# A change to a kernel

A Trainium2 kernel in Tile. Each change is traced through the code before it is run; then its result is given, and at the end why.

## The inputs

From the reference program:

~~~python
kernel_name = 'mk_adj_preln_d2_adj_256_1b63d0'
def setup_inputs(seed: int = 0):
    np.random.seed(seed)
    _w = jnp.asarray
    def _rec_inputs():
        import jax
        import jax.numpy as jnp
        _gk = jax.random.key(seed)
        x = -0.000929 + 1 * jax.random.normal(jax.random.fold_in(_gk, 1), (16, 1024, 256), jnp.float32)
        _w = (1.0 + jnp.arange(1024, dtype=jnp.float32)) ** -0.5
        _w = _w / _w.mean()
        _pij = jnp.clip(0.03125 * _w[:, None] * _w[None, :], 0.0, 1.0)
        _a = jax.random.uniform(jax.random.fold_in(_gk, 2), (16, 1024, 1024)) < _pij
        adj = _a.astype(jnp.int32)
        return x, adj
    x, adj = _rec_inputs()
    def _L0_gnn_setup():
        import jax, jax.numpy as jnp
        import numpy as np
        B, N, E, H = (2, 2048, 256, 4)
        DK = E // H
        key = jax.random.key(seed)
        ks = jax.random.split(key, 7)
        xav = lambda k, shape, fan_in, fan_out: jax.random.uniform(k, shape, minval=-1.0, maxval=1.0, dtype=jnp.float32) * np.sqrt(6.0 / (fan_in + fan_out))
        return {'node_embeddings': jax.random.normal(ks[0], (B, N, E), dtype=jnp.float32), 'adjacency_matrices': jax.random.randint(ks[1], (B, N, N), 0, 2, dtype=jnp.int32), 'Wq': xav(ks[2], (H, E, DK), E, DK), 'Wk': xav(ks[3], (H, E, DK), E, DK), 'Wv': xav(ks[4], (H, E, DK), E, DK), 'Wo': xav(ks[5], (E, E), E, E), 'bo': jnp.zeros((E,), dtype=jnp.float32)}
    _L0_gnn_all = _L0_gnn_setup()
    _L0_gnn_in = {k: v for k, v in _L0_gnn_all.items() if k in ('Wq', 'Wk', 'Wv', 'Wo', 'bo', )}
    del _L0_gnn_all
    def _L1_gnn_setup():
        import math
        import jax, jax.numpy as jnp
        import numpy as np
        B, N, E, H = (1, 4096, 256, 8)
        D = E // H
        key = jax.random.key(seed)
        ks = jax.random.split(key, 10)
        s = 1.0 / math.sqrt(E)
        return {'x': jax.random.normal(ks[0], (B, N, E), dtype=jnp.float32), 'adjacency': jax.random.randint(ks[1], (B, N, N), 0, 2, dtype=jnp.int32), 'Wq': jax.random.normal(ks[2], (E, E), dtype=jnp.float32) * s, 'bq': jnp.zeros((E,), dtype=jnp.float32), 'Wk': jax.random.normal(ks[3], (E, E), dtype=jnp.float32) * s, 'bk': jnp.zeros((E,), dtype=jnp.float32), 'Wv': jax.random.normal(ks[4], (E, E), dtype=jnp.float32) * s, 'bv': jnp.zeros((E,), dtype=jnp.float32), 'Wo': jax.random.normal(ks[5], (E, E), dtype=jnp.float32) * s, 'bo': jnp.zeros((E,), dtype=jnp.float32)}
    _L1_gnn_all = _L1_gnn_setup()
    _L1_gnn_in = {k: v for k, v in _L1_gnn_all.items() if k in ('Wq', 'bq', 'Wk', 'bk', 'Wv', 'bv', 'Wo', 'bo', )}
    del _L1_gnn_all
    return {
        "x": x,
        "adj": adj,
        "L0_gnn_Wq": _L0_gnn_in["Wq"],
        "L0_gnn_Wk": _L0_gnn_in["Wk"],
        "L0_gnn_Wv": _L0_gnn_in["Wv"],
        "L0_gnn_Wo": _L0_gnn_in["Wo"],
        "L0_gnn_bo": _L0_gnn_in["bo"],
        "L1_gnn_Wq": _L1_gnn_in["Wq"],
        "L1_gnn_bq": _L1_gnn_in["bq"],
        "L1_gnn_Wk": _L1_gnn_in["Wk"],
        "L1_gnn_bk": _L1_gnn_in["bk"],
        "L1_gnn_Wv": _L1_gnn_in["Wv"],
        "L1_gnn_bv": _L1_gnn_in["bv"],
        "L1_gnn_Wo": _L1_gnn_in["Wo"],
        "L1_gnn_bo": _L1_gnn_in["bo"],
    }
~~~

## The kernel

This version passes the check below.

~~~python
import math
from contextlib import ExitStack
import concourse.bass as bass
import concourse.tile as tile
from concourse import mybir
from concourse.bass import ts
from concourse.masks import make_identity
from concourse._compat import with_exitstack
F32 = mybir.dt.float32
BF16 = mybir.dt.bfloat16
I32 = mybir.dt.int32
F8 = mybir.dt.float8e4
AF = mybir.ActivationFunctionType
ALU = mybir.AluOpType
PSUM = bass.MemoryType.PSUM
P = 128
EPS = 1e-5
HEADS = (4, 8)
LEAD = 2
LARGE = ("k", "q", "values", "end_half")
COUNTS = ("count", "count_added")
SUM_MIN, SUM_MAX = 1e-15, 1e15
BIG = 1e20
MASKED = 1e30
MIN_INIT = 1e28
class Weights:
    pass
def load_weights(nc, const, a):
    w, loads = Weights(), []
    def mat(src, name):
        t = const.tile([P, 2, 256], F32, tag=name, name=name)
        loads.append((t, src.rearrange("(c p) f -> p c f", p=P)))
        return t
    def row(src, name):
        t = const.tile([P, 256], F32, tag=name, name=name)
        loads.append((t, src.partition_broadcast(P)))
        return t
    def col(src, name):
        t = const.tile([P, 2], F32, tag=name, name=name)
        loads.append((t, src.rearrange("(c p) -> p c", p=P)))
        return t
    w.k, w.q, w.v, w.o = [], [], [], []
    def mats(layer):
        for kind, of in (("k", w.k), ("q", w.q), ("v", w.v), ("o", w.o)):
            of.append(mat(a[f"w{kind}{layer}"], f"w{kind}{layer}"))
    mats(0)
    w.bo = [row(a["bo0"], "bo0"), row(a["bo1"], "bo1")]
    w.bq = col(a["bq1"], "bq1")
    w.bk = col(a["bk1"], "bk1")
    w.bv = col(a["bv1"], "bv1")
    mats(1)
    w.ident = const.tile([P, P], F32, tag="ident", name="ident")
    make_identity(nc, w.ident)
    w.ones = const.tile([P, 64], F32, tag="ones", name="ones")
    nc.gpsimd.memset(w.ones, 1.0)
    w.mhalf = const.tile([P, 4], F32, tag="mhalf", name="mhalf")
    nc.gpsimd.memset(w.mhalf, -0.5)
    return w, loads
def fast_program(ctx, tc, a, w, loads, chk):
    nc = tc.nc
    x, adj, out = a["x"], a["adj"], a["out"]
    B, N, E = x.shape
    NT = N // P
    QH = N // 512
    xp = ctx.enter_context(tc.tile_pool(name="xp", bufs=3))
    adjp = ctx.enter_context(tc.tile_pool(name="adjp", bufs=1))
    actp = ctx.enter_context(tc.tile_pool(name="actp", bufs=2))
    work = ctx.enter_context(tc.tile_pool(name="work", bufs=2))
    pp = ctx.enter_context(tc.tile_pool(name="pp", bufs=2))
    small = ctx.enter_context(tc.tile_pool(name="small", bufs=2))
    ps_s = ctx.enter_context(tc.tile_pool(name="ps_s", bufs=3, space=PSUM))
    ps_o = ctx.enter_context(tc.tile_pool(name="ps_o", bufs=1, space=PSUM))
    dram = ctx.enter_context(
        tc.tile_pool(name="dram", bufs=4, space=bass.MemoryType.DRAM)
    )
    nc.vector.memset(chk, 1.0)
    nc.scalar.activation(chk, chk, AF.Identity)
    def psum_pair(name):
        return ps_s.tile([P, 2, 512], F32, tag="ps_s", name=name)
    xs = {}
    def open_x(b, half):
        t = xp.tile([P, 4, E], F32, tag=f"x{half}", name=f"x_{b}_{half}")
        nc.sync.dma_start(t, x[b, ts(half, 512), :].rearrange("(t p) e -> p t e", p=P))
        xs[b, half] = t
    class Mask:
        def __init__(self, b):
            self.b, self.src, self.flipped, self.m = b, {}, {}, {}
        def load(self, t, at=None):
            if at is None:
                at = adjp.tile([P, N], BF16, tag="adj", name=f"adj_{self.b}_{t}")
            self.src[t] = at
            nc.gpsimd.dma_start(at, adj[self.b, ts(t, P), :])
        def flip(self, t, to=None):
            if to is None:
                to = adjp.tile([P, NT, P], BF16, tag="adjT", name=f"adjT_{self.b}_{t}")
            self.flipped[t] = to
            nc.sync.dma_start_transpose(to, self.src.pop(t))
        def put(self, t):
            qh = t // 4
            if t % 4 == 0:
                self.m[qh] = actp.tile(
                    [P, NT, 512], F8, tag="mask", bufs=5, name=f"mask_{self.b}_{qh}"
                )
            nc.scalar.activation(
                self.m[qh][:, :, ts(t % 4, P)], self.flipped.pop(t), AF.Identity,
                bias=w.mhalf[:, 0:1], saturate=False,
            )
        def second(self, u):
            m = self.m[u // 4][:, ts(u % 4, 2), :]
            nc.vector.tensor_scalar(
                m, m, -0.5, 0.5, op0=ALU.not_equal, op1=ALU.subtract, saturate=False
            )
    class Inputs:
        def __init__(self, b, layer):
            self.b, self.layer, self.n = b, layer, f"{b}_{layer}"
            self.hn, self.hT, self.mv, self.rstd, self.shift = {}, {}, {}, {}, {}
            self.qT = {}
        def stats(self, half, tiles=range(4)):
            n = f"{self.n}_{half}"
            if 0 in tiles:
                self.mv[half] = small.tile([P, 4, 2], F32, tag="mv", name=f"mv_{n}")
            mv = self.mv[half]
            for i in tiles:
                stats = small.tile(
                    [P, nc.vector.BN_STATS_DIM], F32, tag="stats", bufs=1, name=f"st_{n}_{i}"
                )
                nc.vector.bn_stats(stats, xs[self.b, half][:, i, :])
                nc.vector.bn_aggr(mv[:, i, :], stats)
            if 3 in tiles:
                ve = small.tile([P, 4], F32, bufs=1, tag="ve", name=f"ve_{n}")
                nc.gpsimd.tensor_scalar_add(ve, mv[:, :, 1], EPS)
                self.rstd[half] = small.tile([P, 4], F32, tag="rstd", bufs=3, name=f"rstd_{n}")
                nc.gpsimd.tensor_tensor(self.rstd[half], ve, w.mhalf, ALU.pow)
                less = small.tile([P, 4], F32, bufs=1, tag="less", name=f"less_{n}")
                nc.gpsimd.tensor_scalar_mul(less, mv[:, :, 0], -1.0)
                self.shift[half] = small.tile([P, 4], F32, tag="shift", bufs=3, name=f"shift_{n}")
                nc.gpsimd.tensor_mul(self.shift[half], less, self.rstd[half])
        def norm(self, half, tiles=range(4)):
            n = f"{self.n}_{half}"
            if 0 in tiles:
                self.hn[half] = work.tile([P, 4, E], F32, tag="hn", bufs=1, name=f"hn_{n}")
            for i in tiles:
                nc.scalar.activation(
                    self.hn[half][:, i, :], xs[self.b, half][:, i, :], AF.Relu,
                    bias=self.shift[half][:, i : i + 1], scale=self.rstd[half][:, i : i + 1],
                )
        def add_bias(self, half):
            rows = xs[self.b, half]
            nc.gpsimd.dma_start(
                rows, w.bo[self.layer].unsqueeze(1).to_broadcast([P, 4, E]), accum_op=ALU.add
            )
        def turn(self, half):
            hn = self.hn.pop(half)
            self.hT[half] = actp.tile([P, 2, 512], F32, tag="hT", name=f"hT_{self.n}_{half}")
            pt = psum_pair(f"ph_{self.n}_{half}")
            for c in range(2):
                for i in range(4):
                    nc.tensor.transpose(pt[:, c, ts(i, P)], hn[:, i, ts(c, P)], w.ident)
            nc.scalar.copy(self.hT[half], pt)
        def kq(self, half, is_q):
            if half == 0 and not is_q:
                self.kT = actp.tile([P, 2, N], F32, tag="kT", name=f"kT_{self.n}")
                self.v = actp.tile([P, NT, E], F32, tag="v", name=f"v_{self.n}")
            if is_q:
                to = self.qT[half] = actp.tile(
                    [P, 2, 512], F32, tag="qT", bufs=3, name=f"qT_{self.n}_{half}"
                )
            else:
                to = self.kT[:, :, ts(half, 512)]
            wt = w.q if is_q else w.k
            pq = psum_pair(f"pq_{self.n}_{half}_{int(is_q)}")
            for m in range(2):
                for c in range(2):
                    nc.tensor.matmul(
                        pq[:, m, :], wt[self.layer][:, c, ts(m, P)], self.hT[half][:, c, :],
                        start=(c == 0), stop=(c == 1),
                    )
            if self.layer == 0:
                if is_q:
                    nc.vector.tensor_copy(to, pq)
                else:
                    nc.scalar.copy(to, pq)
            else:
                for m in range(2):
                    if is_q:
                        nc.vector.tensor_scalar_add(to[:, m, :], pq[:, m, :], w.bq[:, m : m + 1])
                    else:
                        nc.scalar.activation(
                            to[:, m, :], pq[:, m, :], AF.Identity, bias=w.bk[:, m : m + 1]
                        )
        def test(self):
            for k in range(self.sums.shape[1] // 32):
                for bound, op in ((SUM_MIN, ALU.is_ge), (SUM_MAX, ALU.is_le)):
                    nc.vector.scalar_tensor_tensor(
                        out=chk, in0=self.sums[:, ts(k, 32)], scalar=bound, in1=chk,
                        op0=op, op1=ALU.mult,
                    )
        def k(self, half):
            self.kq(half, False)
        def q(self, half):
            self.kq(half, True)
        def values(self, half):
            pv = psum_pair(f"pv_{self.n}_{half}").rearrange("p a (t e) -> p (a t) e", e=E)
            for i in range(4):
                for c in range(2):
                    nc.tensor.matmul(
                        pv[:, i, :], self.hT[half][:, c, ts(i, P)], w.v[self.layer][:, c, :],
                        start=(c == 0), stop=(c == 1),
                    )
            nc.scalar.copy(self.v[:, ts(half, 4), :], pv)
    class Step:
        pass
    class Group:
        def __init__(self, inp, mask, qh, g, half):
            self.inp, self.mask, self.qh, self.g, self.half = inp, mask, qh, g, half
            self.layer = inp.layer
            self.D = E // HEADS[self.layer]
            self.per = P // self.D
            self.scale = 1.0 / math.sqrt(self.D)
            self.n = f"{inp.n}_{qh}_{g}"
            self.n_f = self.per * 512 // P
            self.last = qh == QH - 1 and g == 1
            self.hurry = False
            self.brief, self.pairs = self.last, False
        def steps(self):
            n_j = NT if self.layer else NT // 2
            for j in range(n_j):
                st = Step()
                st.gr, st.j, st.n, st.last = self, j, f"{self.n}_{j}", j == n_j - 1
                yield st
        def count(self, p, start, stop):
            if start:
                self.s = ps_o.tile([P, 512], F32, tag="pz", name=f"pz_{self.n}")
            for r in range(self.per):
                nc.tensor.matmul(
                    self.s[r * self.D : (r + 1) * self.D, :], w.ones[:, : self.D], p[:, r, :],
                    start=start, stop=stop,
                )
        def count_added(self):
            self.count(self.t, True, True)
        def copy_out(self):
            if self.g == 0:
                self.half.cat = work.tile([P, 2, 512], F32, tag="cat", name=f"cat_{self.n}")
            nc.scalar.copy(self.half.cat[:, self.g, :], self.o)
        def lanes(self, t):
            return t.rearrange("r (c f) -> (r c) f", f=self.n_f)
        def spread(self):
            s = work.tile([P, 512], F32, tag="s", bufs=1, name=f"s_{self.n}")
            nc.scalar.copy(s, self.s)
            inp, k = self.inp, 2 * self.qh + self.g
            if k == 0:
                pool, tag = small, f"sums{self.layer}"
                if self.layer and inp.b == B - 1:
                    pool, tag = adjp, "adj"
                inp.sums = pool.tile(
                    [P, 4 * self.n_f], F32, tag=tag, bufs=1, name=f"sums_{inp.n}"
                )
            self.sn = inp.sums[:, k * self.n_f : (k + 1) * self.n_f]
            lanes = P // self.per
            for r in range(self.per):
                nc.sync.dma_start(
                    self.sn[r * lanes : (r + 1) * lanes, :],
                    s[r * self.D : r * self.D + 1, :].rearrange("r (c f) -> r c f", f=self.n_f),
                )
        def invert(self):
            vn = small.tile([P, self.n_f], F32, tag="vn", bufs=1, name=f"vn_{self.n}")
            nc.vector.reciprocal(vn, self.sn)
            vd = dram.tile([self.per, 512], F32, tag=f"vd{self.layer}", name=f"vd_{self.n}")
            nc.sync.dma_start(self.lanes(vd), vn)
            self.inv = work.tile([P, 512], F32, tag="inv", bufs=1, name=f"inv_{self.n}")
            for r in range(self.per):
                nc.sync.dma_start(
                    self.inv[r * self.D : (r + 1) * self.D, :], vd[r].partition_broadcast(self.D)
                )
        def normalize(self):
            o = self.half.cat[:, self.g, :]
            nc.gpsimd.tensor_mul(o, o, self.inv)
        def finish(self):
            inp, qh = self.inp, self.qh
            inv = work.tile([P, 512], F32, tag="inv", bufs=1, name=f"inv_{self.n}")
            py = psum_pair(f"py_{self.n}").rearrange("p a (t e) -> p (a t) e", e=E)
            rows, cat = xs[inp.b, qh], self.half.cat
            dst = out[inp.b, ts(qh, 512), :].rearrange("(t p) e -> p t e", p=P)
            for h in range(2):
                q = ts(h, 256)
                nc.vector.reciprocal(inv[:, q], self.s[:, q])
                nc.vector.tensor_mul(cat[:, self.g, q], cat[:, self.g, q], inv[:, q])
                for i in (2 * h, 2 * h + 1):
                    for c in range(2):
                        nc.tensor.matmul(
                            py[:, i, :], cat[:, c, ts(i, P)], w.o[self.layer][:, c, :],
                            start=(c == 0), stop=(c == 1),
                        )
            for h in range(2):
                t = ts(h, 2)
                nc.vector.tensor_add(rows[:, t, :], py[:, t, :], rows[:, t, :])
                nc.sync.dma_start(dst[:, t, :], rows[:, t, :])
        def end_half(self):
            inp, qh = self.inp, self.qh
            py = psum_pair(f"py_{self.n}").rearrange("p a (t e) -> p (a t) e", e=E)
            for i in range(4):
                for c in range(2):
                    nc.tensor.matmul(
                        py[:, i, :], self.half.cat[:, c, ts(i, P)], w.o[self.layer][:, c, :],
                        start=(c == 0), stop=(c == 1),
                    )
            rows = xs[inp.b, qh]
            nc.vector.tensor_add(rows, py, rows)
            if self.layer:
                nc.sync.dma_start(
                    out[inp.b, ts(qh, 512), :].rearrange("(t p) e -> p t e", p=P), rows
                )
    def scores(st):
        gr = st.gr
        D = gr.D
        st.ps = [psum_pair(f"ps_{st.n}_{i}") for i in range(2)]
        st.blocks = []
        for i in range(4):
            r, kt = (i, st.j) if gr.layer else (i % 2, 2 * st.j + i // 2)
            st.blocks.append((r, kt))
            nc.tensor.matmul(
                st.ps[i // 2][:, i % 2, :],
                gr.inp.kT[r * D : (r + 1) * D, gr.g, ts(kt, P)],
                gr.inp.qT[gr.qh][r * D : (r + 1) * D, gr.g, :],
                start=True, stop=True,
            )
    def exponentials(st, between):
        gr = st.gr
        odd = st.j % 2
        st.p = pp.tile([P, 4, 512], F32, tag=f"p{odd}", bufs=2 if odd else 7, name=f"p_{st.n}")
        for i in range(2):
            half = st.p[:, ts(i, 2), :]
            kt = st.blocks[2 * i][1]
            nc.vector.scalar_tensor_tensor(
                out=half,
                in0=gr.mask.m[gr.qh][:, kt, :].unsqueeze(1).to_broadcast([P, 2, 512]),
                scalar=BIG, in1=st.ps[i], op0=ALU.mult, op1=ALU.min,
            )
            nc.scalar.activation(half, half, AF.Exp, scale=gr.scale)
            if i == 0:
                for f in between:
                    f()
    def weigh(st):
        gr = st.gr
        D = gr.D
        if st.j == 0:
            gr.o = ps_o.tile([P, 512], F32, tag="po", name=f"po_{gr.n}")
        for i, (r, kt) in enumerate(st.blocks):
            h = gr.g * gr.per + r
            nc.tensor.matmul(
                gr.o[r * D : (r + 1) * D, :], gr.inp.v[:, kt, h * D : (h + 1) * D],
                st.p[:, i, :], start=(kt == 0), stop=(kt == NT - 1),
            )
    def add_tiles(one, two):
        a, b = one.p[:, 0:2, :], one.p[:, 2:4, :]
        nc.vector.tensor_add(a, a, b)
        engine = nc.vector if one.j else nc.gpsimd
        engine.tensor_add(b, two.p[:, 0:2, :], two.p[:, 2:4, :])
        nc.gpsimd.tensor_add(a, a, b)
        if one.j:
            nc.gpsimd.tensor_add(a, a, one.gr.t)
        one.gr.t = a
    def layer_steps(inp, mask):
        steps = []
        for qh in range(QH):
            half = Step()
            for g in range(2):
                steps += Group(inp, mask, qh, g, half).steps()
        return steps
    class Stream:
        def __init__(self, steps):
            self.steps, self.due = steps, {}
        def large(self, i):
            return any(
                f.__name__ in LARGE for f, _ in self.due.get(i, [])
            )
        def later(self, i, f, *args):
            self.due.setdefault(i, []).append((f, args))
        def rank(self, entry):
            return entry[0].__name__ in ("turn", *LARGE)
        def run(self):
            steps = self.steps
            n = len(steps)
            waiting = []
            for i in range(n + LEAD):
                now = steps[i] if i < n else None
                if i >= LEAD:
                    waiting.append(steps[i - LEAD])
                if now:
                    scores(now)
                copies = []
                if i % 2 or not self.large(i):
                    for st in waiting:
                        weigh(st)
                    for st in waiting:
                        if st.gr.layer:
                            self.count_steps(i, st)
                        if st.last:
                            copies.append(st.gr.copy_out)
                            self.end_group(i, st.gr)
                    waiting = []
                due = self.due.pop(i, [])
                for f, args in due:
                    if f.__name__ in COUNTS:
                        f(*args)
                if now:
                    exponentials(now, copies)
                else:
                    for f in copies:
                        f()
                if i % 2 and 3 <= i <= n and steps[i - 2].gr.layer == 0:
                    add_tiles(steps[i - 3], steps[i - 2])
                for f, args in sorted(due, key=self.rank):
                    if f.__name__ not in COUNTS:
                        f(*args)
            while self.due:
                for f, args in self.due.pop(min(self.due)):
                    f(*args)
        def accumulate(self, one, two):
            nc.gpsimd.dma_start(one, two, accum_op=ALU.add)
        def count_steps(self, i, st):
            gr, j = st.gr, st.j
            if gr.hurry and j >= NT - 2:
                if st.last:
                    self.counted(i, gr)
                gr.count(st.p, False, st.last)
            elif j % 2:
                one = self.steps[i - LEAD - 1].p
                if not (gr.brief or gr.pairs) and j == 7:
                    self.accumulate(gr.two, gr.one)
                nc.gpsimd.tensor_add(one, one, st.p)
                if gr.pairs:
                    self.later(i + 2, gr.count, one, j == 1, st.last)
                elif j == 1:
                    gr.one = one
                elif j == 3:
                    self.accumulate(one, gr.one)
                    gr.one = one
                    if gr.brief:
                        self.later(i + 8, gr.count, one, True, False)
                elif gr.brief:
                    self.later(i + (6 if j == 5 else 4), gr.count, one, False, st.last)
                elif j == 5:
                    gr.two = one
                else:
                    self.later(i + 3, self.accumulate, one, gr.two)
                    self.later(i + 8, gr.count, one, True, True)
        def counted(self, i, gr):
            for entry in [e for e in self.due.get(i, []) if e[0] == gr.count]:
                self.due[i].remove(entry)
                gr.count(*entry[1])
        def end_group(self, i, gr):
            if gr.hurry:
                for f in (gr.spread, gr.finish, gr.inp.test):
                    self.later(i, f)
                return
            if gr.layer == 0:
                self.later(i + 4, gr.count_added)
                at = 4, 6, 8, 11
            else:
                at = (8, 12, 17, 19) if gr.qh == 0 else (8, 11, 14)
                if gr.pairs:
                    at = 2, 5, 7, 9
                elif gr.brief:
                    at = 4, 7, 9, 11
            for k, f in zip(at, (gr.spread, gr.invert, gr.normalize)):
                self.later(i + k, f)
            if gr.last:
                k = 7 if gr.layer or gr.inp.b == 0 else 37
                self.later(i + k if gr.inp.b + gr.layer < B - 1 else len(self.steps) + 2, gr.inp.test)
            if gr.g == 1:
                self.later(i + at[3], gr.end_half)
    def open_w(n):
        for _ in range(n):
            t, src = loads.pop(0)
            nc.sync.dma_start(t, src)
    masks = [Mask(b) for b in range(B)]
    inputs = [[Inputs(b, layer) for b in range(B)] for layer in range(2)]
    mask, inp = masks[0], inputs[0][0]
    open_x(0, 0)
    stage = [pp.tile([P, 4, N], BF16, tag="p0", bufs=7, name=f"adj_0{i}") for i in range(2)]
    stage_t = pp.tile([P, 4, NT, P], BF16, tag="p1", bufs=2, name="adjT_0")
    def load(u):
        masks[0].load(u, stage[u // 4][:, u % 4, :])
    open_w(3)
    open_x(0, 1)
    inp.stats(0)
    load(0)
    load(1)
    inp.norm(0)
    inp.stats(1)
    load(2)
    load(3)
    inp.turn(0)
    def flip(u):
        to = stage[0][:, u % 4, :].rearrange("p (t q) -> p t q", q=P)
        masks[0].flip(u, stage_t[:, u, :, :] if u < 4 else to)
    flip(0)
    flip(1)
    open_w(1)
    inp.k(0)
    inp.norm(1)
    for u in range(4, NT):
        load(u)
    inp.q(0)
    inp.turn(1)
    mask.put(0)
    mask.put(1)
    inp.values(0)
    flip(2)
    open_x(1, 0)
    flip(3)
    open_w(5)
    open_x(1, 1)
    inp.k(1)
    mask.put(2)
    mask.put(3)
    inp.q(1)
    inp.values(1)
    open_w(len(loads))
    for half in range(QH):
        inp.add_bias(half)
    def bias_of_v():
        pb = psum_pair("pb")[:, 0, :E]
        for c in range(2):
            nc.tensor.matmul(
                pb, w.bv[:, c : c + 1].to_broadcast([P, P]), w.o[1][:, c, :],
                start=(c == 0), stop=(c == 1),
            )
        nc.vector.tensor_add(w.bo[1], pb, w.bo[1])
    steps = layer_steps(inputs[0][0], masks[0])
    first, second = {0: 0}, {}
    for b in range(B):
        if b + 1 < B:
            first[b + 1] = len(steps)
            steps += layer_steps(inputs[0][b + 1], masks[b + 1])
        second[b] = len(steps)
        steps += layer_steps(inputs[1][b], masks[b])
    for st in steps[-4 * NT :]:
        st.gr.pairs = True
    steps[-1].gr.hurry = True
    stream = Stream(steps)
    later = stream.later
    def norms(inp, half, *at):
        for i, f in zip(at, (inp.stats, inp.stats, inp.norm, inp.norm)):
            later(i, f, half, (0, 1) if i in (at[0], at[2]) else (2, 3))
        later(at[3] + 1, inp.add_bias, half)
    def half_inputs(inp, half, *at):
        for i, f in zip(at, (inp.turn, inp.k, inp.q, inp.values)):
            later(i, f, half)
    for u in range(4, NT):
        later((u - 4) // 2, flip, u)
        later(u - 1, mask.put, u)
    for t in range(NT):
        i = 6 + 2 * t
        later(i - 3, masks[1].load, t)
        later(i - 2, masks[1].flip, t)
        later(i, masks[1].put, t)
    later(9, bias_of_v)
    norms(inputs[0][1], 0, 2, 3, 5, 6)
    half_inputs(inputs[0][1], 0, 7, 8, 10, 12)
    norms(inputs[0][1], 1, 6, 7, 9, 10)
    half_inputs(inputs[0][1], 1, 13, 14, 20, 16)
    for b in range(B - 1):
        mine, a, c = inputs[1][b], first[b + 1], second[b]
        if b == 0:
            norms(mine, 0, a + 5, a + 6, a + 8, a + 9)
            half_inputs(mine, 0, a + 11, a + 12, a + 14, a + 14)
            norms(mine, 1, a + 13, a + 14, a + 15, c)
            half_inputs(mine, 1, c + 1, c + 3, c + 6, c + 4)
        else:
            norms(mine, 0, a - 20, a - 19, a - 16, a - 15)
            half_inputs(mine, 0, a - 13, a, a + 2, a + 8)
            norms(mine, 1, a - 14, a - 10, a - 8, a - 6)
            half_inputs(mine, 1, a - 1, c, c + 6, c + 2)
        for i, u in zip((0, 2, 4, 6, 8, 10, 12, 13), range(NT)):
            later(a + i, masks[b].second, u)
        if b + 2 < B:
            other, mask = inputs[0][b + 2], masks[b + 2]
            later(a + 5, open_x, b + 2, 0)
            later(a + 13, open_x, b + 2, 1)
            if b == 0:
                norms(other, 0, a + 14, a + 15, c + 2, c + 3)
                half_inputs(other, 0, c + 5, c + 8, c + 16, c + 18)
                norms(other, 1, c + 3, c + 4, c + 6, c + 7)
                half_inputs(other, 1, c + 11, c + 22, c + 26, c + 30)
            else:
                norms(other, 0, a + 10, a + 12, a + 13, a + 15)
                half_inputs(other, 0, c + 1, c + 8, c + 16, c + 18)
                norms(other, 1, c, c + 4, c + 5, c + 6)
                half_inputs(other, 1, c + 9, c + 22, c + 26, c + 30)
            for i, t in zip((7, 12, 17, 22, 33, 37, 41, 45), range(NT)):
                later(a + i - 5 + (t > 4), mask.load, t)
                later(a + i - 2, mask.flip, t)
                later(a + i, mask.put, t)
        else:
            last, e = inputs[1][b + 1], c + 32
            norms(last, 0, c + 5, c + 6, c + 8, c + 9)
            half_inputs(last, 0, c + 11, c + 14, c + 16, c + 20)
            norms(last, 1, c + 13, c + 14, c + 16, c + 17)
            half_inputs(last, 1, c + 19, c + 24, e + 6, e + 4)
            for u in range(NT):
                later(c + 8 + 2 * u, masks[b + 1].second, u)
    stream.run()
def verdict(ctx, tc, w, chk):
    nc = tc.nc
    work = ctx.enter_context(tc.tile_pool(name="vwork", bufs=1))
    ps = ctx.enter_context(tc.tile_pool(name="vps", bufs=1, space=PSUM))
    row = work.tile([P, 1], F32, tag="row", name="row")
    nc.vector.tensor_reduce(row, chk, mybir.AxisListType.X, ALU.min)
    tot = ps.tile([1, 1], F32, tag="tot", name="tot")
    nc.tensor.matmul(tot, row, w.ones[:, 0:1], start=True, stop=True)
    bad = work.tile([1, 1], I32, tag="bad", name="bad")
    nc.vector.tensor_scalar(bad, tot, -1.0, float(P), op0=ALU.mult, op1=ALU.add)
    return bad
def careful_program(ctx, tc, a, w):
    nc = tc.nc
    x, adj, out = a["x"], a["adj"], a["out"]
    B, N, E = x.shape
    NT = N // P
    actp = ctx.enter_context(tc.tile_pool(name="cact", bufs=1))
    work = ctx.enter_context(tc.tile_pool(name="cwork", bufs=2))
    small = ctx.enter_context(tc.tile_pool(name="csmall", bufs=4))
    ps_s = ctx.enter_context(tc.tile_pool(name="cps_s", bufs=2, space=PSUM))
    ps_t = ctx.enter_context(tc.tile_pool(name="cps_t", bufs=2, space=PSUM))
    ps_o = ctx.enter_context(tc.tile_pool(name="cps_o", bufs=1, space=PSUM))
    def layer_of(b, layer, xt):
        H = HEADS[layer]
        D = E // H
        per = P // D
        scale = 1.0 / math.sqrt(D)
        hT = actp.tile([P, 2, N], F32, tag="hT", name=f"c_hT_{layer}")
        qT = actp.tile([P, 2, N], F32, tag="qT", name=f"c_qT_{layer}")
        kT = actp.tile([P, 2, N], F32, tag="kT", name=f"c_kT_{layer}")
        v = actp.tile([P, NT, E], F32, tag="v", name=f"c_v_{layer}")
        for t in range(NT):
            n = f"c_{layer}_{t}"
            stats = small.tile([P, nc.vector.BN_STATS_DIM], F32, tag="stats", name=f"st_{n}")
            nc.vector.bn_stats(stats, xt[:, t, :])
            mv = small.tile([P, 2], F32, tag="mv", name=f"mv_{n}")
            nc.vector.bn_aggr(mv, stats)
            ve = small.tile([P, 1], F32, tag="ve", name=f"ve_{n}")
            nc.vector.tensor_scalar_add(ve, mv[:, 1:2], EPS)
            rstd = small.tile([P, 1], F32, tag="rstd", name=f"rstd_{n}")
            nc.gpsimd.tensor_tensor(rstd, ve, w.mhalf[:, 0:1], ALU.pow)
            hn = work.tile([P, E], F32, tag="hn", name=f"hn_{n}")
            nc.vector.tensor_scalar(
                hn, xt[:, t, :], mv[:, 0:1], rstd, op0=ALU.subtract, op1=ALU.mult
            )
            pt = ps_t.tile([P, 2, P], F32, tag="t", name=f"pht_{n}")
            for c in range(2):
                nc.tensor.transpose(pt[:, c, :], hn[:, ts(c, P)], w.ident)
            nc.vector.tensor_scalar_max(hT[:, :, ts(t, P)], pt, 0.0)
        for t in range(NT):
            pv = ps_t.tile([P, E], F32, tag="t", name=f"c_pv_{layer}_{t}")
            for c in range(2):
                nc.tensor.matmul(
                    pv, hT[:, c, ts(t, P)], w.v[layer][:, c, :], start=(c == 0), stop=(c == 1)
                )
            nc.scalar.copy(v[:, t, :], pv)
        for half in range(N // 512):
            for m in range(2):
                for wt, dst in ((w.k[layer], kT), (w.q[layer], qT)):
                    is_q = dst is qT
                    pq = ps_t.tile(
                        [P, 512], F32, tag="t", name=f"c_pq_{layer}_{half}_{m}_{int(is_q)}"
                    )
                    for c in range(2):
                        nc.tensor.matmul(
                            pq, wt[:, c, ts(m, P)], hT[:, c, ts(half, 512)],
                            start=(c == 0), stop=(c == 1),
                        )
                    to = dst[:, m, ts(half, 512)]
                    if layer == 0:
                        nc.vector.tensor_scalar_mul(to, pq, -1.0 if is_q else 1.0)
                    elif is_q:
                        nc.vector.tensor_scalar(
                            to, pq, w.bq[:, m : m + 1], -1.0, op0=ALU.add, op1=ALU.mult
                        )
                    else:
                        nc.vector.tensor_scalar_add(to, pq, w.bk[:, m : m + 1])
        for t in range(NT):
            n = f"c_{layer}_{t}"
            ad = work.tile([P, N], I32, tag="ad", name=f"ad_{n}")
            nc.sync.dma_start(ad, adj[b, ts(t, P), :])
            mask = work.tile([P, N], F32, tag="mask", name=f"mask_{n}")
            nc.gpsimd.tensor_scalar(
                mask, ad, 0.0, MASKED,
                op0=ALU.is_le if layer == 0 else ALU.is_equal, op1=ALU.mult,
            )
            low = small.tile([P, H], F32, tag="low", name=f"low_{n}")
            tot = small.tile([P, H], F32, tag="tot", name=f"tot_{n}")
            o = ps_o.tile([P, H, D], F32, tag="o", name=f"po_{n}")
            for h in range(H):
                c, r0 = h // per, (h % per) * D
                s = ps_s.tile([P, N], F32, tag="s", name=f"ps_{n}_{h}")
                for half in range(N // 512):
                    nc.tensor.matmul(
                        s[:, ts(half, 512)], qT[r0 : r0 + D, c, ts(t, P)],
                        kT[r0 : r0 + D, c, ts(half, 512)], start=True, stop=True,
                    )
                sm = work.tile([P, N], F32, tag="sm", name=f"sm_{n}_{h}")
                nc.vector.tensor_tensor_reduce(
                    out=sm, in0=s, in1=mask, scale=scale, scalar=MIN_INIT,
                    op0=ALU.add, op1=ALU.min, accum_out=low[:, h : h + 1],
                )
                p = work.tile([P, N], F32, tag="p", name=f"p_{n}_{h}")
                nc.scalar.activation(
                    p, sm, AF.Exp, bias=low[:, h : h + 1], scale=-1.0,
                    accum_out=tot[:, h : h + 1],
                )
                for q in range(2):
                    pt = ps_t.tile([P, 4, P], F32, tag="t", name=f"ppt_{n}_{h}_{q}")
                    for k in range(4):
                        nc.tensor.transpose(pt[:, k, :], p[:, ts(4 * q + k, P)], w.ident)
                    sb = work.tile([P, 4, P], F32, tag="pT", name=f"pT_{n}_{h}_{q}")
                    nc.vector.tensor_copy(sb, pt)
                    for k in range(4):
                        kt = 4 * q + k
                        nc.tensor.matmul(
                            o[:, h, :], sb[:, k, :], v[:, kt, h * D : (h + 1) * D],
                            start=(kt == 0), stop=(kt == NT - 1),
                        )
            inv = small.tile([P, H], F32, tag="inv", name=f"inv_{n}")
            nc.vector.reciprocal(inv, tot)
            cat = work.tile([P, E], F32, tag="cat", name=f"cat_{n}")
            nc.vector.tensor_tensor(
                cat.rearrange("p (h d) -> p h d", h=H), o,
                inv.unsqueeze(2).to_broadcast([P, H, D]), ALU.mult,
            )
            pt = ps_t.tile([P, 2, P], F32, tag="t", name=f"pct_{n}")
            for c in range(2):
                nc.tensor.transpose(pt[:, c, :], cat[:, ts(c, P)], w.ident)
            catT = work.tile([P, 2, P], F32, tag="catT", name=f"catT_{n}")
            nc.vector.tensor_copy(catT, pt)
            py = ps_t.tile([P, E], F32, tag="t", name=f"py_{n}")
            for c in range(2):
                nc.tensor.matmul(
                    py, catT[:, c, :], w.o[layer][:, c, :], start=(c == 0), stop=(c == 1)
                )
            y = work.tile([P, E], F32, tag="y", name=f"y_{n}")
            nc.vector.tensor_add(y, py, w.bo[layer])
            nc.vector.tensor_add(xt[:, t, :], xt[:, t, :], y)
    with tc.For_i(0, B, 1) as b:
        xt = actp.tile([P, NT, E], F32, tag="x", name="c_x")
        nc.sync.dma_start(xt, x[b, :, :].rearrange("(t p) e -> p t e", p=P))
        for layer in range(2):
            layer_of(b, layer, xt)
        nc.sync.dma_start(out[b, :, :].rearrange("(t p) e -> p t e", p=P), xt)
@with_exitstack
def kernel_body(
    ctx: ExitStack,
    tc: tile.TileContext,
    x: bass.AP,
    adj: bass.AP,
    wq0: bass.AP,
    wk0: bass.AP,
    wv0: bass.AP,
    wo0: bass.AP,
    bo0: bass.AP,
    wq1: bass.AP,
    bq1: bass.AP,
    wk1: bass.AP,
    bk1: bass.AP,
    wv1: bass.AP,
    bv1: bass.AP,
    wo1: bass.AP,
    bo1: bass.AP,
    out: bass.AP,
):
    nc = tc.nc
    a = dict(
        x=x, adj=adj, wq0=wq0, wk0=wk0, wv0=wv0, wo0=wo0, bo0=bo0, wq1=wq1, bq1=bq1,
        wk1=wk1, bk1=bk1, wv1=wv1, bv1=bv1, wo1=wo1, bo1=bo1, out=out,
    )
    B = x.shape[0]
    const = ctx.enter_context(tc.tile_pool(name="const", bufs=1))
    w, loads = load_weights(nc, const, a)
    chk = const.tile([P, 32], F32, tag="chk", name="chk")
    with ExitStack() as fast, tc.manual_schedule():
        fast_program(fast, tc, a, w, loads, chk)
    bad = verdict(ctx, tc, w, chk)
    flag = nc.values_load(bad[0:1, 0:1], min_val=0, max_val=P)
    with tc.If(flag > 0):
        with ExitStack() as careful:
            careful_program(careful, tc, a, w)
_OUT = ((16, 1024, 256), "float32")
def kernel(**inputs):
    import numpy as _np
    import concourse.bacc as _bacc
    import concourse.tile as _tile
    from concourse import mybir as _mybir
    from concourse.bass_utils import run_bass_kernel_spmd as _run
    def given(name):
        return _np.asarray(inputs[name])
    def heads_last(w):
        return w.transpose(1, 0, 2).reshape(w.shape[1], -1)
    laid = {
        "x": given("x"),
        "adj": given("adj"),
        "wq0": heads_last(given("L0_gnn_Wq")),
        "wk0": heads_last(given("L0_gnn_Wk")),
        "wv0": heads_last(given("L0_gnn_Wv")),
        "wo0": given("L0_gnn_Wo").T,
        "bo0": given("L0_gnn_bo"),
        "wq1": given("L1_gnn_Wq").T,
        "bq1": given("L1_gnn_bq"),
        "wk1": given("L1_gnn_Wk").T,
        "bk1": given("L1_gnn_bk"),
        "wv1": given("L1_gnn_Wv").T,
        "bv1": given("L1_gnn_bv"),
        "wo1": given("L1_gnn_Wo").T,
        "bo1": given("L1_gnn_bo"),
    }
    nc = _bacc.Bacc("TRN2", target_bir_lowering=False, num_devices=1)
    arrays, args = {}, []
    for name, a in laid.items():
        a = _np.ascontiguousarray(a)
        arrays[f"in_{name}_dram"] = a
        args.append(
            nc.dram_tensor(
                f"in_{name}_dram", a.shape, _mybir.dt.from_np(a.dtype), kind="ExternalInput"
            ).ap()
        )
    shape, dtype = _OUT
    args.append(
        nc.dram_tensor(
            "out_0_dram", shape, _mybir.dt.from_np(_np.dtype(dtype)), kind="ExternalOutput"
        ).ap()
    )
    with _tile.TileContext(nc) as tc:
        kernel_body(tc, *args)
    r = _run(nc, [arrays], core_ids=[0])
    return r.results[0]["out_0_dram"]
~~~

## The check

Each version is built for the chip and then run in the instruction-level simulator with its race detector on. The run must end, and the outputs must be finite and agree with the reference within bounds. A version can fail by a data race, a semaphore race, a deadlock, NaN or inf, wrong values, a read of memory that it has not written, or a refusal by the build. The simulator fills memory that was never written with NaN and refuses most reads of bytes that still belong to an earlier tile. Tile gives a tile its slot at its first write; tiles of one tag take their slots in the order in which the code first writes them, while other ready work may be reordered; a deadlock over slots is found when the kernel is built.

## Change 1, to the kernel above

~~~diff
--- before.py
+++ after.py
@@ -221,7 +221,7 @@
             self.n_f = self.per * 512 // P
             self.last = qh == QH - 1 and g == 1
             self.hurry = False
-            self.brief, self.pairs = self.last, False
+            self.brief, self.pairs = self.last and inp.b == B - 2, False
         def steps(self):
             n_j = NT if self.layer else NT // 2
             for j in range(n_j):
@@ -444,7 +444,7 @@
                     gr.two = one
                 else:
                     self.later(i + 3, self.accumulate, one, gr.two)
-                    self.later(i + 8, gr.count, one, True, True)
+                    self.later(i + (6 if gr.last else 8), gr.count, one, True, True)
         def counted(self, i, gr):
             for entry in [e for e in self.due.get(i, []) if e[0] == gr.count]:
                 self.due[i].remove(entry)
@@ -463,6 +463,8 @@
                     at = 2, 5, 7, 9
                 elif gr.brief:
                     at = 4, 7, 9, 11
+                elif gr.last:
+                    at = 6, 8, 10, 11
             for k, f in zip(at, (gr.spread, gr.invert, gr.normalize)):
                 self.later(i + k, f)
             if gr.last:
~~~

### Trace

1. Hunks.
- Hunk 1: `brief` holds only for last groups with `inp.b == B - 2` (14). Layer 0 never uses it. Layer-1 last groups of b=0..13 turn non-brief and use `gr.one`, `gr.two` and the accumulating DMAs on tags `p0`/`p1`.
- Hunk 2: the single `count` (PSUM tag `pz`, bufs=1) comes at i+6 for last groups.
- Hunk 3: spread, invert, normalize and end_half come at 6, 8, 10, 11 (tags `s`, `sums1`, `vn`, `inv`, `cat`, `ps_s`).

2. Layout. Layer-0 blocks have 16 steps and layer-1 blocks 32. first[1]=16, second[0]=32, first[2]=64, second[1]=80. With c=second[b], the last group is steps c+24..c+31. The next block, layer 0 of b+2, starts at N=c+32, and c is even. `steps[-4*NT:]` is layer 1 of b=15, which has `pairs`; that branch is tested before the new ones. b=14 keeps its old path.

3. Deferred weighing. Step j weighs at i=c+26+j unless i is even and `large(i)`. `half_inputs(other, 1, …, c + 22, c + 26, c + 30)` defers j=0 and j=4 by one trip, into the trip of j=1 and j=5. `steps[i - LEAD - 1]` is used only for odd j, where i is odd and nothing is deferred, so it is step j-1. j=7 runs at i=N+1.

4. Sums. One is p0+p1 in the tile of step c+24. At j=3, tile c+26 gets p2+p3 plus `gr.one`. At j=5, `gr.two` is tile c+28. At j=7, `accumulate(gr.two, gr.one)` runs, tile c+30 takes p6+p7, and the last accumulate lands at N+4. `count` follows at N+7 with start and stop both true, reading all eight terms. The arithmetic is complete.

5. Same-trip order at N+7. `count` is in COUNTS and runs before the non-count entries, so `spread` copies the new `self.s`. Invert is at N+9, normalize at N+11 and end_half at N+12. `test` is due at i+7=N+8, after the last spread. For b=13 the condition 13+1<15 still holds.

6. Does the `p0` ring (bufs=7, even j) hold? Tile c+30 is last read by `count` at N+7. Even tiles written by then are c+30, N, N+2, N+4 and N+6, which is five. Tile c+28 is read until N+4, four tiles back. Layer-0 `gr.t` is the group's j=2 tile: for group N..N+3 it is tile N+2, counted at N+9 or later, still within seven. A slot is always released by an earlier-issued read.

7. Does `pz` collide with the first layer-0 group? Its last step N+3 weighs at i=N+5, so `count_added` and `spread` are at N+9, invert at N+11, normalize at N+13. The changed group's `pz` is written and read at N+7, so it is free by N+9. The previous layer-1 group (qh=1, g=0) ends at i=c+25, with count and spread at c+33=N+1, invert N+4 and normalize N+7. That is ahead of the new count too.

8. Single-slot `inv` and `vn`. `inv` is written at N+4 and read at N+7; written N+9 and read N+11; written N+11 again by the layer-0 invert and read N+13. The clash is at N+11: the layer-1 `normalize` reads the old `inv` while the layer-0 `invert` needs its slot. The normalize entry was appended at i=N+1 and the invert entry at i=N+5. Both have rank False and `sorted` is stable, so normalize is issued first. The invert's DMA waits on a GpSimd instruction that needs nothing issued later, so no cycle forms. `vn` is written and consumed inside one call.

9. `cat` (bufs=2). The layer-1 qh=1 tile lives until end_half at N+12, where 11 is the same offset as the old brief path. The layer-0 qh=0 tile is written at N+5. The next one belongs to group N+8..N+11 and is copied at N+13, after the release at N+12.

10. Does end_half at N+12 disturb weighing? The offset is unchanged, so `large` is the same. The normalize at N+11 precedes it. `sums1` has bufs=1 and is tested at N+8, long before the next layer-1 k=0 spread. `s` is written at N+7 and N+9, each read by DMAs of the same call.

11. Added instructions. The extra accumulating DMAs are issued from GpSimd, which the Trainium skill (DMA: Bandwidth & Descriptors) names as the engine for accumulation, in fp32 to fp32. It warns about concurrent access to the destination; these tiles are tracked pool tiles, written before and read after in code order. The adjacency loads share that queue, but for their slot they wait only on a `flip` issued earlier. No tag or shape is added, so space is unchanged.

12. Weighing. No step found a fault. The riskiest access is the single `inv` slot at N+11, closed by the append order in `later` and the stable `sorted(due, key=self.rank)`. A slot deadlock would be the residual risk. The version is expected to pass.

Verdict before the run: it passes the check (chance of passing: 88 in 100).

### Result

The version passed the check. It also gave the right result on a Trainium2 chip.

## Why change 1 passed

A near version deadlocked:

~~~text
DeadlockException: Deadlock detected!
Tile pz_14_1_1_1_20299 (needed by I-20300, InstMatmult from kernel.py::235) is waiting for a slot of tag 'pz' of pool 'ps_o' (bufs=1); all of that tag's slots are held by pz_15_1_0_0_20255.
If the tiles on a line above must be live at the same time, raise bufs= for their tag or give some of them another tag.
  line 827, in kernel: with _tile.TileContext(nc) as tc:
~~~

From that version to this one:

~~~diff
--- before.py
+++ after.py
@@ -222,5 +222,5 @@
             self.last = qh == QH - 1 and g == 1
             self.hurry = False
-            self.pairs = False
+            self.brief, self.pairs = self.last and inp.b == B - 2, False
         def steps(self):
             n_j = NT if self.layer else NT // 2
@@ -427,5 +427,5 @@
             elif j % 2:
                 one = self.steps[i - LEAD - 1].p
-                if not gr.pairs and j == 7:
+                if not (gr.brief or gr.pairs) and j == 7:
                     self.accumulate(gr.two, gr.one)
                 nc.gpsimd.tensor_add(one, one, st.p)
@@ -437,4 +437,8 @@
                     self.accumulate(one, gr.one)
                     gr.one = one
+                    if gr.brief:
+                        self.later(i + 8, gr.count, one, True, False)
+                elif gr.brief:
+                    self.later(i + (6 if j == 5 else 4), gr.count, one, False, st.last)
                 elif j == 5:
                     gr.two = one
@@ -458,4 +462,6 @@
                 if gr.pairs:
                     at = 2, 5, 7, 9
+                elif gr.brief:
+                    at = 4, 7, 9, 11
                 elif gr.last:
                     at = 6, 8, 10, 11
~~~

The weak place is the single `pz` slot (`ps_o`, bufs=1). By the code, `count` with `start` takes it and `spread` frees it, so two groups may not overlap there. Let N be the first step after a layer-1 block.

For b=0..13 layer 0 follows. The new `count` and `spread` both fall at N+7, and `count_added` comes at N+9.

After b=14 comes layer 1 of b=15, with `pairs`. Its first group counts at N+5, N+7, N+9 and N+11, and spreads at N+11. `self.last and inp.b == B - 2` keeps b=14 on the `brief` path, where all three counts and `spread` fall at N+5. Those counts were queued before the first count of b=15, and that `spread` needs no later matmul.

The near version drops `brief`, so b=14 counts at N+7, inside that window. The message names the pair: `pz_14_1_1_1_20299` waits on `pz_15_1_0_0_20255`. The likely cycle is that I-20300 stands ahead of the matmuls that the holder's `spread` needs. The Trainium skill, "PSUM — Partial Sum Buffer", states that matmuls start and complete in program order. Tile found this while building, so no program resulted.

The trace in hindsight. One detail of step 1 is false: it puts the accumulating DMAs on tags `p0`/`p1`, but `one`, `gr.one` and `gr.two` are tiles of even steps, so those DMAs touch `p0` only. 

Step 2 decided it with "b=14 keeps its old path", and step 7 cleared `pz` for b=0..13 (N+7 against N+9). The trace never asked why b=14 is exempt. Step 12 ranked `inv` at N+11 as riskiest, while the near version's deadlock lies on `pz` between b=14 and the `pairs` group.

Step 3 omits that `inp.k` at N (`a - 13, a, a + 2, a + 8`) also defers j=6 to N+1, which is harmless.

The build settles the remaining doubt about a slot deadlock, `inv` included. The chip run gave the right result with the added accumulating DMAs.

To carry over. When a change moves the first write of a bufs=1 tile such as `pz` to a later step, list the first write and last read of that tag for each kind of block that can follow, the final blocks included. A condition such as `inp.b == B - 2` marks a neighbour with a different timetable.
